# Layer 1 attention: placement of the squared queries and keys that feed the half-norm matmuls, and the operands that read them

A Trainium2 kernel in raw Bass, reviewed for correctness before it was run.

## The reference

~~~python
import numpy as np
import jax
import jax.numpy as jnp
def _softmax(x, axis=-1):
    return jax.nn.softmax(x, axis=axis)
def _gelu(x):
    return jax.nn.gelu(x, approximate=True)
def _silu(x):
    return jax.nn.silu(x)
def _sigmoid(x):
    return jax.nn.sigmoid(x)
def _layernorm(x, axis=-1, eps=1e-05):
    m = jnp.mean(x, axis=axis, keepdims=True)
    v = jnp.var(x, axis=axis, keepdims=True)
    return (x - m) / jnp.sqrt(v + eps)
def _scatter_add(tgt, idx, src, axis=0):
    return tgt.at[idx].add(src)
def _segment_sum(src, seg, n):
    return jax.ops.segment_sum(src, seg, n)
kernel_name = 'mk_gnn_preln_d2_gnn_r8_d529f2'
def setup_inputs(seed: int=0):
    np.random.seed(seed)
    _w = jnp.asarray
    def _rec_inputs():
        import jax
        import jax.numpy as jnp
        _gk = jax.random.key(seed)
        x = -0.0002117 + 1 * jax.random.normal(jax.random.fold_in(_gk, 1), (6250, 512), jnp.float32)
        src = jax.random.randint(jax.random.fold_in(_gk, 2), (100000,), 0, 6250, jnp.int32)
        dst = jnp.minimum((6250 * jax.random.uniform(jax.random.fold_in(_gk, 3), (100000,)) ** 2.0).astype(jnp.int32), 49999)
        _o = jnp.argsort(dst, stable=True)
        src = src[_o]
        dst = dst[_o]
        return (x, src, dst)
    x, src, dst = _rec_inputs()
    def _L0_gnn_setup():
        import jax, jax.numpy as jnp
        import numpy as np
        N_NODES = 6250
        N_EDGES = 200000
        N_HEADS = 8
        IN_DIM = 512
        OUT_DIM = 64
        LRELU_ALPHA = 0.2
        key = jax.random.key(seed)
        k1, k2, k3, k4, k5 = jax.random.split(key, 5)
        x = jax.random.normal(k1, (N_NODES, IN_DIM), dtype=jnp.float32)
        W = jax.random.normal(k2, (N_HEADS, IN_DIM, OUT_DIM), dtype=jnp.float32) * (1.0 / np.sqrt(IN_DIM))
        att_w = jax.random.normal(k3, (N_HEADS, 2 * OUT_DIM), dtype=jnp.float32) * (1.0 / np.sqrt(2 * OUT_DIM))
        src = jax.random.randint(k4, (N_EDGES,), 0, N_NODES, dtype=jnp.int64 if jax.config.read('jax_enable_x64') else jnp.int32).astype(jnp.int32)
        dst = jax.random.randint(k5, (N_EDGES,), 0, N_NODES, dtype=jnp.int32)
        return {'x': x, 'W': W, 'att_w': att_w, 'src': src, 'dst': dst}
    _L0_gnn_all = _L0_gnn_setup()
    _L0_gnn_in = {k: v for k, v in _L0_gnn_all.items() if k in ('W', 'att_w')}
    del _L0_gnn_all
    def _L1_gnn_setup():
        import jax, jax.numpy as jnp
        import numpy as np
        B = 32
        MAXN = 256
        HEADS = 8
        DH = 64
        M = 256
        D = 512
        EPS = 1e-05
        KEPS = 1e-06
        def _batchnorm(x, g, b):
            mu = jnp.mean(x, axis=0)
            var = jnp.mean((x - mu) ** 2, axis=0)
            return (x - mu) * jax.lax.rsqrt(var + EPS) * g + b
        def _forward(x, batch, edge_index, norm1_g, norm1_b, norm2_g, norm2_b, W_conv, b_conv, Wq, Wk, Wv, Wo, proj):
            N = x.shape[0]
            E = edge_index.shape[1]
            h = x
            xn = _batchnorm(x, norm1_g, norm1_b)
            msg = xn[edge_index[0]]
            agg = jax.ops.segment_sum(msg, edge_index[1], num_segments=N)
            deg = jax.ops.segment_sum(jnp.ones((E,), x.dtype), edge_index[1], num_segments=N)
            agg = agg / jnp.maximum(deg, 1.0)[:, None]
            conv_out = jax.nn.relu(agg @ W_conv + b_conv)
            counts = jax.ops.segment_sum(jnp.ones((N,), jnp.int32), batch, num_segments=B)
            offsets = jnp.concatenate([jnp.zeros((1,), jnp.int32), jnp.cumsum(counts)[:-1]])
            pos = jnp.arange(N, dtype=jnp.int32) - offsets[batch]
            h_dense = jnp.zeros((B, MAXN, D), x.dtype).at[batch, pos].set(h)
            mask = jnp.zeros((B, MAXN), bool).at[batch, pos].set(True)
            def heads(t, W):
                return (t @ W).reshape(B, MAXN, HEADS, DH).transpose(0, 2, 1, 3)
            q, k, v = (heads(h_dense, Wq), heads(h_dense, Wk), heads(h_dense, Wv))
            scale = DH ** (-0.25)
            def phi(t, is_query):
                t = t * scale
                u = jnp.einsum('bhnd,md->bhnm', t, proj)
                diag = 0.5 * jnp.sum(t * t, axis=-1, keepdims=True)
                if is_query:
                    m_ = jnp.max(u, axis=-1, keepdims=True)
                else:
                    m_ = jnp.max(u, axis=(-2, -1), keepdims=True)
                return jnp.exp(u - diag - jax.lax.stop_gradient(m_)) / np.sqrt(M) + KEPS
            qf = phi(q, True)
            kf = phi(k, False) * mask[:, None, :, None]
            vm = v * mask[:, None, :, None]
            kv = jnp.einsum('bhnm,bhnd->bhmd', kf, vm)
            z = 1.0 / (jnp.einsum('bhnm,bhm->bhn', qf, kf.sum(axis=2)) + KEPS)
            attn = jnp.einsum('bhnm,bhmd->bhnd', qf, kv) * z[..., None]
            attn = attn.transpose(0, 2, 1, 3).reshape(B, MAXN, D) @ Wo
            h_attn = attn[batch, pos]
            return _batchnorm(conv_out + h_attn + h, norm2_g, norm2_b)
        key = jax.random.key(seed)
        ks = jax.random.split(key, 10)
        sizes = 1024 + np.arange(B) * 131 % 1025
        N = int(sizes.sum())
        E = N * 8
        batch = jnp.asarray(np.repeat(np.arange(B), sizes), dtype=jnp.int32)
        edge_index = jax.random.randint(ks[0], (2, E), 0, N, dtype=jnp.int32)
        s = 1.0 / np.sqrt(D)
        return {'x': jax.random.normal(ks[1], (N, D), jnp.float32), 'batch': batch, 'edge_index': edge_index, 'norm1_g': jnp.ones((D,), jnp.float32), 'norm1_b': jnp.zeros((D,), jnp.float32), 'norm2_g': jnp.ones((D,), jnp.float32), 'norm2_b': jnp.zeros((D,), jnp.float32), 'W_conv': jax.random.normal(ks[2], (D, D), jnp.float32) * s, 'b_conv': jnp.zeros((D,), jnp.float32), 'Wq': jax.random.normal(ks[3], (D, D), jnp.float32) * s, 'Wk': jax.random.normal(ks[4], (D, D), jnp.float32) * s, 'Wv': jax.random.normal(ks[5], (D, D), jnp.float32) * s, 'Wo': jax.random.normal(ks[6], (D, D), jnp.float32) * s, 'proj': jax.random.normal(ks[7], (M, DH), jnp.float32)}
    _L1_gnn_all = _L1_gnn_setup()
    _L1_gnn_in = {k: v for k, v in _L1_gnn_all.items() if k in ('norm1_g', 'norm1_b', 'norm2_g', 'norm2_b', 'W_conv', 'b_conv', 'Wq', 'Wk', 'Wv', 'Wo', 'proj')}
    del _L1_gnn_all
    return {'x': x, 'src': src, 'dst': dst, 'L0_gnn_W': _L0_gnn_in['W'], 'L0_gnn_att_w': _L0_gnn_in['att_w'], 'L1_gnn_norm1_g': _L1_gnn_in['norm1_g'], 'L1_gnn_norm1_b': _L1_gnn_in['norm1_b'], 'L1_gnn_norm2_g': _L1_gnn_in['norm2_g'], 'L1_gnn_norm2_b': _L1_gnn_in['norm2_b'], 'L1_gnn_W_conv': _L1_gnn_in['W_conv'], 'L1_gnn_b_conv': _L1_gnn_in['b_conv'], 'L1_gnn_Wq': _L1_gnn_in['Wq'], 'L1_gnn_Wk': _L1_gnn_in['Wk'], 'L1_gnn_Wv': _L1_gnn_in['Wv'], 'L1_gnn_Wo': _L1_gnn_in['Wo'], 'L1_gnn_proj': _L1_gnn_in['proj']}
def reference(x, src, dst, L0_gnn_W, L0_gnn_att_w, L1_gnn_norm1_g, L1_gnn_norm1_b, L1_gnn_norm2_g, L1_gnn_norm2_b, L1_gnn_W_conv, L1_gnn_b_conv, L1_gnn_Wq, L1_gnn_Wk, L1_gnn_Wv, L1_gnn_Wo, L1_gnn_proj):
    import jax
    import jax.numpy as jnp
    def _L0_gnn_ref(x, W, att_w, src, dst):
        import jax, jax.numpy as jnp
        import numpy as np
        N_NODES = 6250
        N_EDGES = 200000
        N_HEADS = 8
        IN_DIM = 512
        OUT_DIM = 64
        LRELU_ALPHA = 0.2
        outs = []
        for h in range(N_HEADS):
            feat = x @ W[h]
            a1 = att_w[h, :OUT_DIM]
            a2 = att_w[h, OUT_DIM:]
            alpha_s = feat @ a1
            alpha_d = feat @ a2
            logit = jax.nn.leaky_relu(alpha_s[src] + alpha_d[dst], LRELU_ALPHA)
            m = jax.ops.segment_max(logit, src, num_segments=N_NODES)
            e = jnp.exp(logit - m[src])
            denom = jax.ops.segment_sum(e, src, num_segments=N_NODES)
            att = e / denom[src]
            agg = jax.ops.segment_sum(att[:, None] * feat[dst], src, num_segments=N_NODES)
            outs.append(jax.nn.relu(agg))
        return jnp.concatenate(outs, axis=1)
    def _L1_gnn_ref(x, batch, edge_index, norm1_g, norm1_b, norm2_g, norm2_b, W_conv, b_conv, Wq, Wk, Wv, Wo, proj):
        import jax, jax.numpy as jnp
        import numpy as np
        B = 32
        MAXN = 256
        HEADS = 8
        DH = 64
        M = 256
        D = 512
        EPS = 1e-05
        KEPS = 1e-06
        def _batchnorm(x, g, b):
            mu = jnp.mean(x, axis=0)
            var = jnp.mean((x - mu) ** 2, axis=0)
            return (x - mu) * jax.lax.rsqrt(var + EPS) * g + b
        def _forward(x, batch, edge_index, norm1_g, norm1_b, norm2_g, norm2_b, W_conv, b_conv, Wq, Wk, Wv, Wo, proj):
            N = x.shape[0]
            E = edge_index.shape[1]
            h = x
            xn = _batchnorm(x, norm1_g, norm1_b)
            msg = xn[edge_index[0]]
            agg = jax.ops.segment_sum(msg, edge_index[1], num_segments=N)
            deg = jax.ops.segment_sum(jnp.ones((E,), x.dtype), edge_index[1], num_segments=N)
            agg = agg / jnp.maximum(deg, 1.0)[:, None]
            conv_out = jax.nn.relu(agg @ W_conv + b_conv)
            counts = jax.ops.segment_sum(jnp.ones((N,), jnp.int32), batch, num_segments=B)
            offsets = jnp.concatenate([jnp.zeros((1,), jnp.int32), jnp.cumsum(counts)[:-1]])
            pos = jnp.arange(N, dtype=jnp.int32) - offsets[batch]
            h_dense = jnp.zeros((B, MAXN, D), x.dtype).at[batch, pos].set(h)
            mask = jnp.zeros((B, MAXN), bool).at[batch, pos].set(True)
            def heads(t, W):
                return (t @ W).reshape(B, MAXN, HEADS, DH).transpose(0, 2, 1, 3)
            q, k, v = (heads(h_dense, Wq), heads(h_dense, Wk), heads(h_dense, Wv))
            scale = DH ** (-0.25)
            def phi(t, is_query):
                t = t * scale
                u = jnp.einsum('bhnd,md->bhnm', t, proj)
                diag = 0.5 * jnp.sum(t * t, axis=-1, keepdims=True)
                if is_query:
                    m_ = jnp.max(u, axis=-1, keepdims=True)
                else:
                    m_ = jnp.max(u, axis=(-2, -1), keepdims=True)
                return jnp.exp(u - diag - jax.lax.stop_gradient(m_)) / np.sqrt(M) + KEPS
            qf = phi(q, True)
            kf = phi(k, False) * mask[:, None, :, None]
            vm = v * mask[:, None, :, None]
            kv = jnp.einsum('bhnm,bhnd->bhmd', kf, vm)
            z = 1.0 / (jnp.einsum('bhnm,bhm->bhn', qf, kf.sum(axis=2)) + KEPS)
            attn = jnp.einsum('bhnm,bhmd->bhnd', qf, kv) * z[..., None]
            attn = attn.transpose(0, 2, 1, 3).reshape(B, MAXN, D) @ Wo
            h_attn = attn[batch, pos]
            return _batchnorm(conv_out + h_attn + h, norm2_g, norm2_b)
        return _forward(x, batch, edge_index, norm1_g, norm1_b, norm2_g, norm2_b, W_conv, b_conv, Wq, Wk, Wv, Wo, proj)
    edge_index = jnp.stack([src, dst])
    batch0 = jnp.zeros((6250,), jnp.int32)
    h = jnp.maximum(_layernorm(x, axis=-1), 0.0)
    x = x + _L0_gnn_ref(h, L0_gnn_W, L0_gnn_att_w, src, dst)
    h = jnp.maximum(_layernorm(x, axis=-1), 0.0)
    x = x + _L1_gnn_ref(h, batch0, edge_index, L1_gnn_norm1_g, L1_gnn_norm1_b, L1_gnn_norm2_g, L1_gnn_norm2_b, L1_gnn_W_conv, L1_gnn_b_conv, L1_gnn_Wq, L1_gnn_Wk, L1_gnn_Wv, L1_gnn_Wo, L1_gnn_proj)
    return x
_drawn_inputs = setup_inputs
def setup_inputs(seed=0):
    import zlib
    import numpy as np
    out = dict(_drawn_inputs(seed))
    spreads = {'L1_gnn_norm1_g': (1.0, 0.2),
     'L1_gnn_norm1_b': (0.0, 0.1),
     'L1_gnn_norm2_g': (1.0, 0.2),
     'L1_gnn_norm2_b': (0.0, 0.1),
     'L1_gnn_b_conv': (0.0, 0.1)}
    factors = {'L1_gnn_Wq': 6.865,
     'L1_gnn_Wk': 7.09,
     'L1_gnn_Wv': 6.741,
     'L1_gnn_Wo': 7.141,
     'L1_gnn_proj': 8.0}
    for name, (base, spread) in spreads.items():
        noise = np.random.default_rng([zlib.crc32(name.encode()), seed]).standard_normal(out[name].shape)
        drawn = base * np.exp(spread * noise) if base else spread * noise
        out[name] = jnp.asarray(drawn.astype(out[name].dtype))
    for name, factor in factors.items():
        out[name] = (out[name] * factor).astype(out[name].dtype)
    return out
~~~

## The kernel before

This version failed with a data race:

~~~text
RaceCondition: Single-core race (core 0)
WRITE(big) without proper synchronization with prior op READ(big) which is PE instruction #4874, but this WRITE is only synchronized with PE instructions through #4866.
Prior Instruction I-8602 :  PE Matmult out=[dt.float32@psE_set:[[512, 128], [1, 512]]] in=[dt.float32@big_set+16896:[[17408, 128], [1, 512]], dt.float32@big_set+6016:[[17408, 128], [1, 128]]] start_tensor_calc=False stop_tensor_calc=True tile_size=(128, 128) tile_position=(0, 0)  update:S[att_pe]++1
Current Instruction I-2648 : ACT Activation out=[dt.float32@big_set+16896:[[17408, 128], [1, 512]]] in=[dt.float32@onehot_set+512:[[2048, 128], [1, 512]], 0, 1, 0] func=ActivationFunctionType.Square  update:S[att_act]++1
~~~

Parts that the change does not touch are left out, as marked.

~~~python
from contextlib import ExitStack
import concourse.bass as bass
from concourse import mybir
P = 128
F32 = mybir.dt.float32
BF16 = mybir.dt.bfloat16
I32 = mybir.dt.int32
I16 = mybir.dt.int16
ALU = mybir.AluOpType
ACT = mybir.ActivationFunctionType
AX_X = mybir.AxisListType.X
N = 6250
E = 100000
D = 512
KD = D // P
H, O = 8, 64
TILES = (N + P - 1) // P
LAST = N - (TILES - 1) * P
HO = O + 1
ACC_W = H * HO
ROW_W = ACC_W + H
LN_EPS = 1e-5
KEPS = 1e-6
SLOPE = 0.2
BIG = 1e30
COLS = 1024
ROW_BITS = 10
ALL_BITS = 17
EDGE_ROWS, EDGE_COLS = 125, 800
PAD_COLS = COLS - EDGE_COLS
LOT, LOT1 = 256, P
SHIFT = 13
MINOR_MASK = (1 << SHIFT) - 1
KEY_BASE = 0x20000000
NO_NODE = TILES * P + P - 1
PAD_MINOR = 7 << 10
PAD_SPAN = COLS // 4
assert N <= PAD_MINOR and 2 * (P - 1) + PAD_SPAN <= min(N, 1 << 10) and PAD_COLS <= PAD_SPAN
AD_W = 14 * D
assert EDGE_ROWS * EDGE_COLS == E and 2 * PAD_COLS >= LOT - 1 and 2 * TILES <= P and P * COLS == 1 << ALL_BITS
SB = COLS // P
LOTS = SB // 2
ROWS = -(-(E + TILES * (LOT - 1)) // COLS)
ROWS1 = -(-(E + TILES * (LOT1 - 1)) // COLS)
OFF = 128.0
BATCHES = ROWS // 2
CH = 2 * SB
LB = 2 * LOTS
HALF_W = ACC_W // 2
BIG_W = SB * D + SB // 2 * D + AD_W + 4 * COLS
assert ROWS % 2 == 0 and CH * H == P and BATCHES % 2 == 1
MAXN = 256
NT = MAXN // P
M = 256
MT = M // P
DH = 64
SCALE = DH ** -0.25
# ... lines 58 to 68 left out
def build(nc, x, src, dst, W0, att_w, norm1_g, norm1_b, norm2_g, norm2_b, W_conv, b_conv, Wq, Wk, Wv, Wo, proj, out):
    with ExitStack() as ctx:
        def sb(name, shape, dt):
            return ctx.enter_context(nc.sbuf_tensor(name, shape, dt))
        def pb(name, shape, dt):
            return ctx.enter_context(nc.psum_tensor(name, shape, dt))
        def sem(name):
            return ctx.enter_context(nc.semaphore(name))
        v, s, g, pet = nc.vector, nc.scalar, nc.gpsimd, nc.tensor
        feat_table = nc.dram_tensor("feat_table", (TILES * P, ROW_W), F32).ap()
        mask_table = nc.dram_tensor("mask_table", (P * SB * H, P), BF16).ap()
        chunk_table = nc.dram_tensor("chunk_table", (2, P * SB), BF16).ap()
        slot_nodes = nc.dram_tensor("slot_nodes", (P, COLS), BF16).ap()
        x1_table = nc.dram_tensor("x1_table", (TILES * P, D), F32).ap()
        h1_table = nc.dram_tensor("h1_table", (TILES * P, D), F32).ap()
# ... lines 84 to 150 left out
        Wprod = rows_flat[:, KD * D:2 * KD * D].rearrange("p (k h o) -> p k h o", k=KD, h=H)
        attb = oh_flat[:, 0:H * 2 * O].rearrange("p (h a o) -> p h a o", h=H, a=2)
        hbuf = ad_flat[:, 0:2 * D].rearrange("p (a d) -> p a d", a=2)
        hTbuf = ad_flat[:, 2 * D:4 * D].rearrange("p (a d) -> p a d", a=2)
# ... lines 155 to 167 left out
        psCD = pb("psCD", [P, 3 * 512], F32)
        psC, psD = psCD[:, 0:COLS], psCD[:, COLS:3 * 512]
        psE = pb("psE", [P, 512], F32)
        onehot_ps = psC[:, 0:512].bitcast(BF16)
        look_ps_of = psC[:, 512:512 + 2 * SB * 3 * H].rearrange("p (q b n h) -> p q b n h", q=2, b=SB, n=3)
        logit_ps = psC[:, 512 + 2 * SB * 3 * H:512 + 2 * SB * 3 * H + P]
        weight_ps, ends_ps, carry_ps, scale_ps = (
            [ps[:, at:at + width] for ps in (psD, psE)]
# ... lines 176 to 238 left out
        DENSE_PAIRS = TILES // 2
        CROSSINGS = 2 * (ALL_BITS - ROW_BITS)
# ... lines 241 to 256 left out
        ROW_PARTS = ((1, 4), (5, 5), (6, 6), (7, 7), (8, 8), (9, 9), (10, 10))
        HALF = len(ROW_PARTS)
        ORDER = [item for n in range(HALF) for item in (("rows", n), ("A", n))]
        ORDER += [item for n in range(CROSSINGS - HALF) for item in (("B", n), ("A", HALF + n))]
        ORDER += [("B", n) for n in range(CROSSINGS - HALF, CROSSINGS)]
        EARLY_CROSSINGS = [item for item in ORDER[:2 * CROSSINGS] if item[0] != "rows"]
        assert EARLY_CROSSINGS[-1] == ("A", CROSSINGS - 1)
        DENSE_AT = (2, 4, 4, 2, 4, 2, 4) + (1, 3, 3, 1, 3, 0, 3, 3, 0, 3, 3, 0, 1, 0)
# ... lines 265 to 296 left out
        ADD_CREDIT = 2
        LOT1_CREDIT, ADD1_CREDIT = 3 * SB, 3
        RING_CREDIT = 2 * LB
        OWN = LB - 2
        RUN_STEPS, CARRY_STEPS, TOP_STEPS = 4, 6, 7
        head_cols = acc_flat.rearrange("p (t h w) -> p t h w", t=TILES, w=HO)
        class Batch:
# ... lines 304 to 307 left out
            def __call__(self, per, plus):
                return self.c * per + plus if self.i is None else self.i * (2 * per) + (self.c * per + plus)
            def pair(self, per, plus):
                return self.c // 2 * per + plus if self.i is None else self.i * per + (self.c // 2 * per + plus)
        def batch(n):
            return Batch(None, n)
# ... lines 314 to 342 left out
        QUADS = TILES // 4
# ... lines 344 to 430 left out
        def layer0_scalar(act, link, links):
# ... lines 432 to 448 left out
            def weigh_late(b, a):
                act.wait_ge(late_known, b(1, 1))
                for u in (2 * a, 2 * a + 1):
                    for h in range(H):
                        part = ring[:, b.k, u, h * HO:(h + 1) * HO]
                        at = (u - 2 * OWN) * H + h
                        ins = s.activation(part, part, ACT.Copy, scale=late_weights[:, at:at + 1])
                    ins.then_inc(late_weighted, 1)
            def feed(b, this=None):
# ... lines 458 to 486 left out
                weigh_late(batch(BATCHES - 1), a)
            act.wait_ge(moments, 1)
            s.activation(stat[:, 2, :], var1, ACT.Sqrt, bias=small[:, 0:1]).then_inc(var1_ready, 1)
            act.wait_ge(rstd1_ready, 1)
            def make_h1(target, t):
                return s.activation(target, acc[:, bass.ds(t, 1), 0:D].rearrange("p a d -> p (a d)"), ACT.Relu,
                                    scale=stat[:, 3, bass.ds(t, 1)], bias=stat[:, 1, bass.ds(t, 1)])
            def square_h1(q):
                s.activation(hsq[:, q, :], hout[:, q, :], ACT.Square).then_inc(squared, 1)
            for q in range(4):
                make_h1(hout[:, q, :], q).then_inc(h1_ready, 1)
                act.wait_ge(h1_ready, q + 1)
                square_h1(q)
            for n in range(NT):
                make_h1(hA[:, n, :], n).then_inc(hA_ready, 1)
            def make_quads(first, last):
                with act.Fori(first, last) as i:
                    for q in range(4):
                        act.wait_ge(h_summed, i * 4 + (q - 3))
                        act.wait_ge(h1_stored[q], i * 16)
                        act.sem_inc(hold, 1)
                        make_h1(hout[:, q, :], i * 4 + q).then_inc(h1_ready, 1)
                        act.wait_ge(h1_ready, i * 4 + (q + 1))
                        act.wait_ge(sq_summed, i * 4 + (q - 3))
                        act.sem_inc(hold, 1)
                        square_h1(q)
            done = SACT.done
            make_quads(1, 3)
            SPE.wait(act, "hT")
            done(s.copy(hT.rearrange("p k n -> p (k n)"), psC[:, :]), "hT")
            SPE.wait(act, "projT")
            done(s.copy(projT, psE[:, 0:M]), "projT")
            make_quads(3, 6)
            SPE.wait(act, "qT")
            done(s.mul(qT.rearrange("p k n -> p (k n)"), psC[:, :], SCALE), "qT")
            make_quads(6, 9)
            SPE.wait(act, "kT")
            done(s.mul(kT.rearrange("p k n -> p (k n)"), psC[:, :], SCALE), "kT")
            SACT.wait(act, "kT")
            s.activation(q_squares, qT, ACT.Square)
            s.activation(k_squares[0], kT[:, 0:2, :], ACT.Square)
            done(s.activation(k_squares[1], kT[:, 2:4, :], ACT.Square), "sq")
            make_quads(9, QUADS)
            act.wait_ge(h_summed, TILES - 4)
            act.wait_ge(h1_stored[0], 16 * QUADS)
            act.sem_inc(hold, 1)
            make_h1(hout[:, 0, :], TILES - 1).then_inc(h1_ready, 1)
            act.wait_ge(h1_ready, TILES)
            act.wait_ge(sq_summed, TILES - 4)
            square_h1(0)
            layer1_scalar(act, link, links, put_indices)
        def layer0_vector(dve, link, links):
            def make_onehotT(b, q):
                dve.wait_ge(row_loaded[q], b(16, 16))
                wait_count(dve, turned_ps, b(2, q - 1))
                v.tensor_scalar(onehotT[q], nodes_all[:, q, :], iota_col[:, 0:1], None,
                                ALU.is_equal).then_inc(onehotT_ready, 1)
            def scan_runs(b, start):
                forward, backward = start
                ins = v.tensor_tensor_scan(runs[:, 0, :], breaks[:, b.k, 0:P], logit, forward, ALU.add, ALU.max)
                then = v.tensor_tensor_scan(runs[:, 1, :], breaks[:, b.k, 1:P + 1][:, ::-1], logit[:, ::-1], backward,
                                            ALU.add, ALU.max)
                return ins, then
            def local_runs(b):
                dve.wait_ge(masks_in[b.k], b.pair(32, 32))
                dve.wait_ge(logit_kept, b(1, 1))
                v.scalar_tensor_tensor(logit, logit, SLOPE, logit, ALU.mult, ALU.max).then_inc(run_step, 1)
                dve.wait_ge(run_step, b(RUN_STEPS, 1))
                for ins in scan_runs(b, (-BIG, -BIG)):
                    ins.then_inc(run_step, 1)
                dve.wait_ge(run_step, b(RUN_STEPS, 3))
                v.tensor_tensor(ends, chunk_of[:, :, :], runs[:, :, P - 1:P].broadcast_to([P, 2, CH]),
                                ALU.mult).then_inc(run_step, 1)
            def carry_runs(b):
                continues, passes = chunk_marks[0:H, b.k, 0, :], chunk_marks[0:H, b.k, 1, :]
                now, last = running[0:H, b.k, :], running[0:H, 1 - b.k, CH:CH + 1]
                v.tensor_copy(now[:, 0:1], last).then_inc(carry_step, 1)
                dve.wait_ge(ends_done, b(1, 1))
                v.tensor_tensor(first_in[0:H, :], ends_ps[b.k][0:H, CH:2 * CH], continues, ALU.add).then_inc(carry_step, 1)
                dve.wait_ge(carry_step, b(CARRY_STEPS, 1))
                v.tensor_tensor_scan(now[:, 1:CH + 1], passes, ends_ps[b.k][0:H, 0:CH], now[:, 0:1], ALU.add,
# ... lines 568 to 618 left out
            def pass_batch(this, nxt):
                aft = nxt.ahead(1) if nxt else None
                if this:
                    tiles = load_tiles(dve, tileA, this(2, 0))
# ... lines 623 to 731 left out
        def layer0_tensor(pe):
            def look_up(b, q, tiles):
# ... lines 734 to 737 left out
                for u in range(SB):
                    ins = pet.matmul(look_ps_of[:, q, u, :, :].rearrange("p n h -> p (n h)"),
                                     onehotT[q][:, u * P:(u + 1) * P],
                                     look[:, bass.ds(tiles[u // 2], 1), :, :].rearrange("p a n h -> p (a n h)"),
                                     start=True, stop=True)
                ins.then_inc(look_ps, 1)
            def turn_onehot(b, q):
                wait_count(pe, onehot_ready, b(2, q))
                for u in range(SB):
                    ins = pet.transpose(onehot_ps[:, u * P:(u + 1) * P], onehotT[q][:, u * P:(u + 1) * P], ident_b)
                ins.then_inc(turned_ps, 1)
            def turn_logits(b):
# ... lines 750 to 769 left out
            def lot(b, a):
# ... lines 771 to 773 left out
                if a < OWN:
                    pe.wait_ge(weighted, b(OWN, a + 1))
                else:
                    pe.wait_ge(late_weighted, b(2 * (LB - OWN), 2 * (a + 1 - OWN)))
                pe.wait_ge(lot_added, b(LB, a + ADD_CREDIT - 1))
# ... lines 779 to 798 left out
                    if a == 4:
                        sum_ends(nxt)
                        turn_onehot(nxt, 1)
                    if a == 5:
                        spread_carries(nxt)
                    if a == 6:
                        for q in range(2):
                            look_up(aft, q, tiles[q])
                        spread_factors(nxt)
                        turn_weights(nxt)
            pe.wait_ge(look_ready, 1)
            for q in range(2):
                look_up(batch(0), q, load_tiles(pe, tileA, q))
            pass_batch(None, batch(0))
            with pe.Fori(0, BATCHES // 2) as i:
                for c in range(2):
                    pass_batch(Batch(i, c), Batch(i, c + 1))
            pass_batch(batch(BATCHES - 1), None)
            layer1_tensor(pe)
        def blocks(flat_view):
            return flat_view.rearrange("p (k d) -> p k d", k=KD)
        Wc_s = blocks(ad_flat[:, 0:KD * D])
        Wq_s = blocks(ad_flat[:, 4 * D:8 * D])
        Wk_s = blocks(ad_flat[:, 8 * D:12 * D])
        Wv_s = blocks(wk[:, :, :].rearrange("p a c -> p (a c)"))
        Wo_s = blocks(keys[:, :, :].rearrange("p a c -> p (a c)"))
        proj_s = rows2_flat[:, 0:2 * MT * DH].rearrange("p (t u d) -> p t u d", t=MT, u=2)
        projT = rows2_flat[:, 256:256 + M]
        ones_mat = onehotT0[:, :].bitcast(F32)[:, 0:P]
        SCRATCH = 28 * ACC_W
        at = [SCRATCH]
        def scratch(width):
            at[0] += width
            assert at[0] <= TILES * ACC_W
            return acc_flat[:, at[0] - width:at[0]]
        attnT = scratch(KD * MAXN).rearrange("p (k n) -> p k n", k=KD)
        hT = rows2_flat[:, 2 * D:2 * D + KD * MAXN].rearrange("p (k n) -> p k n", k=KD)
        qT = nodes_all[:, :, :].rearrange("p q c -> p (q c)").bitcast(F32).rearrange("p (j n) -> p j n", j=KD)
        kT = oh_flat[:, 0:KD * MAXN].rearrange("p (j n) -> p j n", j=KD)
        q_squares = oh_flat[:, 1024:1024 + KD * MAXN].rearrange("p (j n) -> p j n", j=KD)
        k_squares = [half_of[:, :].bitcast(F32).rearrange("p (j n) -> p j n", j=2) for half_of in onehotT]
        values = scratch(NT * H * (DH + 1)).rearrange("p (t h d) -> p t h d", t=NT, h=H)
        uk = scratch(H * NT * M).rearrange("p (h t m) -> p h t m", h=H, t=NT)
        qfT = scratch(2 * MT * MAXN).rearrange("p (q t n) -> p q t n", q=2, t=MT)
        kvs = scratch(2 * MT * (DH + 1)).rearrange("p (q t d) -> p q t d", q=2, t=MT)
        SELECT_AT = at[0]
        select_last = scratch(P)
        qf = oh_flat[:, 1024:2048].rearrange("p (q t m) -> p q t m", q=2, t=NT)
        attn = oh_flat[:, 0:NT * D].rearrange("p (t d) -> p t d", t=NT)
        look_f32 = look_flat.bitcast(F32)
        hA = look_f32[:, 0:NT * D].rearrange("p (t d) -> p t d", t=NT)
        hattn = hA
        dg = small[:, 16:48]
        mxk = small[:, 48:56]
        mxq = small[:, 56:72]
        bias_k = stat[:, 0, 0:16]
        bias_q = stat[:, 0, 16:32]
        km8 = stat[:, 2, 0:1]
        kmd = stat[:, 2, 8:16]
        zden = stat[:, 2, 16:20]
        Wqkv_loaded = sem("Wqkv_loaded")
        proj_loaded = sem("proj_loaded")
        Wo_loaded = sem("Wo_loaded")
        Wc_loaded = sem("Wc_loaded")
        vec_loaded = sem("vec_loaded")
        bc_loaded = sem("bc_loaded")
        hs = range(H)
        SPE = Steps(sem("att_pe"), ["hT", "projT", "qT", "kT", "v0", "v1", "diag"] + [f"uk{h}" for h in hs] +
                    ["kmT", "kmB", "uq0", "uq1", "kv0"] +
                    [n for h in hs for n in [f"qfT{h}"] + ([f"uq{h + 2}"] if h < H - 2 else []) +
                     ([f"kv{h + 1}"] if h < H - 1 else []) + [f"at{h}"]] + ["aT", "wo", "last"])
        SACT = Steps(sem("att_act"), ["hT", "projT", "qT", "kT", "sq"] + [f"uk{h}" for h in hs] + [f"ek{h}" for h in hs] +
                     ["eq0", "eq1"] + [n for h in hs for n in [f"qfT{h}"] + ([f"eq{h + 2}"] if h < H - 2 else [])] +
                     ["aT", "wo"])
        SDVE = Steps(sem("att_dve"), ["ones", "v0", "v1", "diag", "sel", "ones_mat"] + [f"mk{h}" for h in range(4)] +
                     ["sums"] + [f"mk{h}" for h in range(4, H)] +
                     ["km", "kmd", "bk", "mq0", "bq0", "kf0", "mq1", "bq1", "kv0", "qf0"] +
                     [n for h in hs for n in ([f"kf{h + 1}"] if h < H - 1 else []) +
                      ([f"mq{h + 2}", f"bq{h + 2}"] if h < H - 2 else []) +
                      ([f"kv{h + 1}", f"qf{h + 1}"] if h < H - 1 else []) +
                      [f"zd{h}", f"zr{h}", f"at{h}"]] + ["hat0", "hat1"])
        colsum = stat[:, 1, 0:8]
        vecs = alphas[:, :, :].rearrange("p t c -> p (t c)")
        g1c, b1c = vecs[:, 0:KD], vecs[:, 4:4 + KD]
        mean_c, var_c, scale_c, shift_c, sd_c = (vecs[:, 8 + 4 * n:12 + 4 * n] for n in range(5))
        shift_rows, bias_rows = (ad_flat[:, (4 + n) * D:(5 + n) * D] for n in range(2))
        shift_wide = rows2_flat[:, D:D + KD * P].rearrange("p (k m) -> p k m", k=KD)
        y_ps = psB[:, :].rearrange("p (q d) -> p q d", q=2)
        bn1_sd = sem("bn1_sd")
        bn1_step = sem("bn1_step")
        SHIFT_ROW = 9
        bn1_shift = sem("bn1_shift")
# ... lines 891 to 894 left out
        CYCLE = 2 * RING1
        assert RING1 == 3
        class Row:
            def __init__(self, i, c):
                self.i, self.c, self.q, self.place = i, c, c % 2, c % RING1
            def __call__(self, per, plus):
                return self.c * per + plus if self.i is None else self.i * (CYCLE * per) + (self.c * per + plus)
            def turn(self, per, plus):
                n = self.c // RING1
                return n * per + plus if self.i is None else self.i * (2 * per) + (n * per + plus)
            def ahead(self, n):
                return Row(self.i, self.c + n)
        def lot1_sums(r, b):
            return (psA, psB, psC)[(r.c * SB + b) % 3]
        def each_row(engine, first, do):
            turns = ROWS1 // CYCLE
            for c in range(first, CYCLE if first else 0):
                do(Row(None, c))
            with engine.Fori(1 if first else 0, turns) as i:
                for c in range(CYCLE):
                    do(Row(i, c))
# ... lines 916 to 925 left out
        aggT = rowsf[:, 4 * D:6 * D].rearrange("p (q d) -> p q d", q=2)
        ysq = oh_flat[:, 0:2 * D].rearrange("p (q d) -> p q d", q=2)
        ysum, ysum2 = oh_flat[:, 2 * D:3 * D], oh_flat[:, 3 * D:4 * D]
        rdeg = stat[:, 3, :]
        indc = stat[:, 1, :]
# ... lines 931 to 952 left out
        obuf = rowsf[:, 4 * D:8 * D].rearrange("p (q d) -> p q d", q=4)
        tbuf = oh_flat[:, 0:4 * D].rearrange("p (q d) -> p q d", q=4)
        def w_by_block(w):
            return w.rearrange("(k p) d -> p k d", p=P)
# ... lines 957 to 968 left out
        def layer1_sync(sp):
# ... lines 970 to 973 left out
            sp.dma_start(Wc_s, w_by_block(W_conv)).then_inc(Wc_loaded, 16)
            SPE.wait(sp, "kT")
            sp.dma_start(bias_rows, row_of(b_conv).broadcast_to([P, D])).then_inc(bc_loaded, 16)
            SPE.wait(sp, "wo")
# ... lines 978 to 1008 left out
        def layer1_gpsimd(pool):
# ... lines 1010 to 1013 left out
            pool.wait_ge(colsum_ps, 1)
            SPE.wait(pool, "kT")
            pool.sem_inc(hold, 1)
            def gather_row(r):
# ... lines 1018 to 1063 left out
        def layer1_scalar(act, link, links, put_indices):
# ... lines 1065 to 1090 left out
            for h in hs:
                SPE.wait(act, f"qfT{h}")
                if h >= 2:
                    SPE.wait(act, f"at{h - 2}")
                done(s.copy(qfT[:, h % 2, :, :].rearrange("p t n -> p (t n)"), psC[:, h % 2 * 512:h % 2 * 512 + 512]), f"qfT{h}")
                if h < H - 2:
                    exp_q(h + 2)
# ... lines 1098 to 1107 left out
            def turn_out(t, q, first=False):
                act.wait_ge(aggT_ps, t + 1)
                if not first:
                    act.wait_ge(conv_ps, t - 1)
                s.copy(aggT[:, q, :], psC[:, q * 512:(q + 1) * 512]).then_inc(aggT_ready, 1)
            def keep_y(t, q, first=False):
                act.wait_ge(y_ready, t + 1)
# ... lines 1115 to 1117 left out
                s.activation(ysq[:, q, :], acc[:, bass.ds(t, 1), 0:D].rearrange("p a d -> p (a d)"),
                             ACT.Square).then_inc(y_kept, 1)
            turn_out(0, 0, True)
            turn_out(1, 1, True)
# ... lines 1122 to 1131 left out
        def layer1_vector(dve, link, links):
# ... lines 1133 to 1139 left out
            SPE.wait(dve, "diag")
            done(v.tensor_copy(dg, psC[:, 512:544]), "diag")
            done(v.tensor_copy(select_last, ident[:, P - 1:P].broadcast_to([P, P])), "sel")
            done(v.memset(ones_mat, 1.0), "ones_mat")
# ... lines 1144 to 1156 left out
            dve.wait_ge(colsum_ps, 1)
            done(v.tensor_copy(colsum, psC[:, 0:8]), "sums")
            dve.wait_ge(vec_loaded, 32)
            SDVE.wait(dve, "sums")
# ... lines 1161 to 1173 left out
            SPE.wait(dve, "kmT")
            done(v.tensor_reduce(km8[0:H, :], psC[0:H, 0:P], AX_X, ALU.max), "km")
            SDVE.wait(dve, "km")
            done(v.tensor_scalar(kmd[0:H, :], ident[0:H, 0:H], km8[0:H, :], None, ALU.mult), "kmd")
            SPE.wait(dve, "kmB")
            done(v.scalar_tensor_tensor(bias_k.rearrange("p (h t) -> p h t", t=NT),
                                        psC[:, 512:512 + H].unsqueeze(2).broadcast_to([P, H, NT]), -1.0,
                                        dg[:, 16:32].rearrange("p (h t) -> p h t", t=NT), ALU.mult, ALU.subtract), "bk")
            def max_q(h):
# ... lines 1183 to 1227 left out
            node_numbers = psD[:, 0:P]
            step(v.memset(acc_flat[:, SCRATCH + KD * MAXN:SELECT_AT], 0.0))
            link(v.tensor_copy(tile_of_chunk, tileB))
            link(v.tensor_copy(node_numbers, iota_row[:, :]))
# ... lines 1232 to 1240 left out
            SPE.wait(dve, "wo")
            step(v.memset(acc_flat[:, SCRATCH:SCRATCH + KD * MAXN], 0.0))
            SPE.wait(dve, "last")
            step(v.memset(acc_flat[:, SELECT_AT:], 0.0))
# ... lines 1245 to 1316 left out
                                ALU.mult).then_inc(scaled, 1)
                dve.wait_ge(scaled, t + 1)
                v.tensor_tensor(tbuf[:, q, :], tbuf[:, q, :], shift_ps2, ALU.add).then_inc(shifted, 1)
            for q in range(4):
                finish(q, q, True)
            with dve.Fori(1, QUADS) as i:
                for q in range(4):
                    finish(i * 4 + q, q)
            finish(TILES - 1, 0)
        def layer1_tensor(pe):
            done = SPE.done
            pe.sem_inc(lot1_ps, LOT1_CREDIT)
            pe.wait_ge(hA_ready, NT)
            for k in range(KD):
                for t in range(NT):
                    ins = pet.transpose(psC[:, k * MAXN + t * P:k * MAXN + (t + 1) * P], hA[:, t, k * P:(k + 1) * P], ident)
            done(ins, "hT")
            pe.wait_ge(proj_loaded, 32)
            for t in range(MT):
                ins = pet.transpose(psE[:, t * P:(t + 1) * P], proj_s[:, t, :, :].rearrange("p u d -> p (u d)"), ident)
            done(ins, "projT")
            SACT.wait(pe, "hT")
            pe.wait_ge(Wqkv_loaded, 48)
            for w, name in ((Wq_s, "qT"), (Wk_s, "kT")):
                if name == "kT":
                    SACT.wait(pe, "qT")
                for j in range(KD):
                    for k in range(KD):
                        ins = pet.matmul(psC[:, j * MAXN:(j + 1) * MAXN], w[:, k, j * P:(j + 1) * P], hT[:, k, :],
                                         start=(k == 0), stop=(k == KD - 1))
                done(ins, name)
            SACT.wait(pe, "projT")
            for t, ps in enumerate((psD, psE)):
                for k in range(KD):
                    ins = pet.matmul(ps[:, :], hT[:, k, t * P:(t + 1) * P], Wv_s[:, k, :], start=(k == 0), stop=(k == KD - 1))
                done(ins, f"v{t}")
            SACT.wait(pe, "sq")
            for n in range(2):
                for j in range(KD):
                    part = q_squares[:, j, :] if n == 0 else k_squares[j // 2][:, j % 2, :]
                    for t in range(NT):
                        c = 512 + n * 16 + 4 * j + t
                        ins = pet.matmul(psC[:, c:c + 3:2], part[:, t * P:(t + 1) * P], half[:, :], start=True, stop=True)
            done(ins, "diag")
            pe.wait_ge(sums_out, 2)
            def half_bank(h):
                return (psA, psB)[h // 2 % 2][:, h % 2 * 512:h % 2 * 512 + 512]
            def features(tT, h, name):
                j, o = h // 2, DH * (h % 2)
                for t in range(NT):
                    ins = pet.matmul(half_bank(h)[:, t * M:(t + 1) * M], tT[o:o + DH, j, t * P:(t + 1) * P],
                                     projT[o:o + DH, :], start=True, stop=True)
                done(ins, f"{name}{h}")
            for h in hs:
                if h == 4:
                    for k in range(2 * KD):
                        ins = pet.matmul(psC[:, k:k + 1], (hsum, hsqsum)[k // KD][:, (k % KD) * P:(k % KD + 1) * P],
                                         ones[:, 0:1], start=True, stop=True)
                    ins.then_inc(colsum_ps, 1)
                if h >= 4:
                    SACT.wait(pe, f"uk{h - 4}")
                features(kT, h, "uk")
            pe.wait_ge(bn1_shift, 1)
            pe.wait_ge(Wc_loaded, 16)
            SDVE.wait(pe, "v1")
            for k in range(KD):
                ins = pet.matmul(psE[:, :], shift_wide[:, k, :], Wc_s[:, k, :], start=(k == 0), stop=(k == KD - 1))
            ins.then_inc(bn1_ps, 1)
            SDVE.wait(pe, f"mk{H - 1}")
            done(pet.transpose(psC[0:H, 0:P], mxk, ident), "kmT")
            SDVE.wait(pe, "kmd")
            done(pet.matmul(psC[:, 512:512 + H], ones_mat[0:H, :], kmd[0:H, :], start=True, stop=True), "kmB")
            SACT.wait(pe, f"uk{H - 1}")
            def sum_kv(h):
                SDVE.wait(pe, f"kf{h}")
                SDVE.wait(pe, f"kv{h - 1}" if h >= 1 else "diag")
                for mt in range(MT):
                    c = h % 2 * 256 + mt * (DH + 1)
                    for t in range(NT):
                        ins = pet.matmul(psD[:, c:c + DH + 1], uk[:, h, t, mt * P:(mt + 1) * P], values[:, t, h, :],
                                         start=(t == 0), stop=(t == NT - 1))
                done(ins, f"kv{h}")
            features(qT, 0, "uq")
            features(qT, 1, "uq")
            sum_kv(0)
            for h in hs:
                SDVE.wait(pe, f"qf{h}")
                if h >= 2:
                    SACT.wait(pe, f"qfT{h - 2}")
                else:
                    SDVE.wait(pe, "bk")
                for mt in range(MT):
                    for t in range(NT):
                        c = h % 2 * 512 + mt * MAXN + t * P
                        ins = pet.transpose(psC[:, c:c + P], qf[:, h % 2, t, mt * P:(mt + 1) * P], ident)
                done(ins, f"qfT{h}")
                if h < H - 2:
                    if h + 2 >= 4:
                        SACT.wait(pe, f"eq{h - 2}")
                    features(qT, h + 2, "uq")
                if h < H - 1:
                    sum_kv(h + 1)
                SACT.wait(pe, f"qfT{h}")
                SDVE.wait(pe, f"kv{h}")
                if h >= 1:
                    SDVE.wait(pe, f"at{h - 1}")
                else:
                    pe.wait_ge(bn1_step, SHIFT_ROW)
                for t in range(NT):
# ... lines 1426 to 1432 left out
            for k in range(KD):
                for t in range(NT):
                    ins = pet.transpose(psA[:, k * MAXN + t * P:k * MAXN + (t + 1) * P], attn[:, t, k * P:(k + 1) * P], ident)
            done(ins, "aT")
            SACT.wait(pe, "aT")
# ... lines 1438 to 1456 left out
            def turn(t, q, first=False):
# ... lines 1458 to 1460 left out
                for k in range(KD):
                    ins = pet.transpose(psC[:, q * 512 + k * P:q * 512 + (k + 1) * P], aggn[:, q, k * P:(k + 1) * P], ident)
                ins.then_inc(aggT_ps, 1)
            def convolve(t, q, first=False):
# ... lines 1465 to 1485 left out
        N_CONST = 13
        @block.sync
        def _(sp):
# ... lines 1489 to 1508 left out
            sp.wait_ge(fields, 1)
            sp.dma_start(slot_nodes, oh_flat.bitcast(BF16)[:, 0:COLS]).then_inc(slots_stored, 16)
            sp.wait_ge(masks_ready, 2)
            copies = mask_table.rearrange("(r b h) p -> r b h p", b=SB, h=H)
# ... lines 1513 to 1518 left out
        def _(pool):
# ... lines 1520 to 1527 left out
            const(g.affine_select(out=ident, in_=ident, compare_op=ALU.not_equal, fill=1.0, base=0,
                                  pattern=[[-1, P]], channel_multiplier=1))
            const(g.iota(part[:, 0:1], [[0, 1]], base=0, channel_multiplier=1))
            const(g.iota(iota_pad[:, :], [[1, PAD_COLS]], base=0, channel_multiplier=0,
                         allow_small_or_imprecise_dtypes=True))
# ... lines 1533 to 1545 left out
        def _(act):
# ... lines 1547 to 1573 left out
            for t in range(TILES):
                if t >= 2:
                    act.wait_ge(act_link, links[0] - 1)
                s.activation(junk[:, t % 2, :], acc[:, t, 0:D], ACT.Square, bias=stat[:, 1, t:t + 1],
                             accum_out=stat[:, 2, t:t + 1]).then_inc(act_link, 1)
                links[0] += 1
# ... lines 1580 to 1585 left out
            def copy_hT(t, q, first=False):
                act.wait_ge(hT_ps, t + 1)
                if not first:
                    act.wait_ge(feat_ps, t - 1)
                s.copy(hTbuf[:, q, :], psC[:, 0:D]).then_inc(hT_ready, 1)
            def copy_feat(t, q, stores):
                act.wait_ge(feat_ps, t + 1)
# ... lines 1593 to 1621 left out
        def _(dve):
# ... lines 1623 to 1628 left out
            v.memset(ones[:, :], 1.0).then_inc(dve_link, 1)
            v.memset(half[:, :], 0.0).then_inc(dve_link, 1)
            v.tensor_copy(ident_b, ident).then_inc(dve_link, 1)
            links[0] += 3
            dve.wait_ge(dve_link, links[0])
            for u in range(2):
                link(v.memset(half[u * DH:(u + 1) * DH, u:u + 1], 0.5))
            link(v.tensor_scalar(part[:, 2:3], part[:, 0:1], 1, None, ALU.logical_shift_right))
            link(v.tensor_scalar(part[:, 3:4], part[:, 0:1], 1, None, ALU.bitwise_and))
            link(v.tensor_tensor(part[:, 1:2], part[:, 0:1], part[:, 2:3], ALU.bitwise_xor))
            link(v.tensor_scalar(signi[:, 0:1], part[:, 0:1], 1, None, ALU.bitwise_and))
            for k in range(ALL_BITS - ROW_BITS):
                link(v.tensor_scalar(signi[:, k + 1:k + 2], part[:, 1:2], k, 1, ALU.logical_shift_right, ALU.bitwise_and))
            link(v.tensor_scalar(signs[:, :], signi[:, :], -2.0, 1.0, ALU.mult, ALU.add))
            link(v.tensor_scalar(padc[:, 0:1], part[:, 3:4], float(PAD_COLS), None, ALU.mult))
            link(v.tensor_scalar(padc[:, 1:2], part[:, 2:3], float(P), float(P - 1 - NO_NODE), ALU.mult, ALU.add))
            link(v.tensor_scalar(iota_pad[:, :], iota_pad[:, :], padc[:, 0:1], None, ALU.add))
            link(v.tensor_scalar(pad_keys[:, :], pad_keys[:, :], KEY_BASE, None, ALU.bitwise_or))
# ... lines 1647 to 1700 left out
            def stage(srt, j, mirror, source, target):
                dve.wait_ge(srt.step, srt.steps)
                def halves(buf):
                    w = buf.rearrange("p (n two h) -> p n two h", two=2, h=1 << j)
                    return w[:, :, 0, :], (w[:, :, 1, ::-1] if mirror else w[:, :, 1, :])
                (a, b), (low, high) = halves(source), halves(target)
                if source is srt.ps:
# ... lines 1708 to 1728 left out
            def sort_crossed(srt, n):
                m = ROW_BITS + 1 + n // 2
                assert srt.plan[n] == (srt.steps, srt.at), (srt.plan[n], srt.steps, srt.at)
                dve.wait_ge(srt.turned, n + 1)
                for i, j in enumerate(range(ROW_BITS - 1, -1, -1) if n % 2 else range(m - ROW_BITS - 1, -1, -1)):
                    stage(srt, j, False, srt.ps if i == 0 else srt.bufs[:, srt.at, :], srt.bufs[:, srt.at ^ 1, :])
                if n % 2 and m < ALL_BITS:
# ... lines 1736 to 1744 left out
            def slot_fields(sorted_keys, other, minor_t, node_t, tile_t, turns, first):
# ... lines 1746 to 1756 left out
                if first:
                    dve.wait_ge(Wa_ready, 1)
                    v.tensor_copy(oh_flat.bitcast(BF16)[:, 0:COLS], wk2).then_inc(fields, 1)
                    link(v.tensor_tensor(joined[:, 1:COLS], segment[:, 1:COLS], segment[:, 0:COLS - 1], ALU.is_equal))
                    dve.wait_ge(row_joined, 1)
# ... lines 1762 to 1903 left out
_INS = ['x', 'src', 'dst', 'L0_gnn_W', 'L0_gnn_att_w', 'L1_gnn_norm1_g', 'L1_gnn_norm1_b', 'L1_gnn_norm2_g',
        'L1_gnn_norm2_b', 'L1_gnn_W_conv', 'L1_gnn_b_conv', 'L1_gnn_Wq', 'L1_gnn_Wk', 'L1_gnn_Wv', 'L1_gnn_Wo',
        'L1_gnn_proj']
def kernel(**inputs):
# ... lines 1908 to 1913 left out
    for name in _INS:
        a = _np.ascontiguousarray(inputs[name])
        arrays[f"in_{name}_dram"] = a
        args.append(nc.dram_tensor(f"in_{name}_dram", a.shape, _mybir.dt.from_np(a.dtype), kind="ExternalInput").ap())
    args.append(nc.dram_tensor("out_0_dram", (N, D), _mybir.dt.float32, kind="ExternalOutput").ap())
# ... lines 1919 to 1922 left out
~~~

## The change

The Performer features need half the squared norm of every scaled query and key. ScalarE squares `qT` and `kT`, and TensorE sums each head's 64 rows by a matmul against the two-column `half` matrix. The change moves the squared keys out of the two one-hot buffers, the second of which lies on bytes that TensorE still reads as the value weights, into the buffer of the first 256 nodes' features, `hA`, which has already been transposed into `hT`. Both square buffers become flat 1024-column views, so one activation covers each and the matmuls slice them by one offset.

~~~diff
--- before.py
+++ after.py
@@ -522,11 +522,10 @@
             make_quads(6, 9)
             SPE.wait(act, "kT")
             done(s.mul(kT.rearrange("p k n -> p (k n)"), psC[:, :], SCALE), "kT")
             SACT.wait(act, "kT")
-            s.activation(q_squares, qT, ACT.Square)
-            s.activation(k_squares[0], kT[:, 0:2, :], ACT.Square)
-            done(s.activation(k_squares[1], kT[:, 2:4, :], ACT.Square), "sq")
+            s.activation(q_squares, qT.rearrange("p j n -> p (j n)"), ACT.Square)
+            done(s.activation(k_squares, kT.rearrange("p j n -> p (j n)"), ACT.Square), "sq")
             make_quads(9, QUADS)
             act.wait_ge(h_summed, TILES - 4)
             act.wait_ge(h1_stored[0], 16 * QUADS)
             act.sem_inc(hold, 1)
@@ -834,10 +833,9 @@
         attnT = scratch(KD * MAXN).rearrange("p (k n) -> p k n", k=KD)
         hT = rows2_flat[:, 2 * D:2 * D + KD * MAXN].rearrange("p (k n) -> p k n", k=KD)
         qT = nodes_all[:, :, :].rearrange("p q c -> p (q c)").bitcast(F32).rearrange("p (j n) -> p j n", j=KD)
         kT = oh_flat[:, 0:KD * MAXN].rearrange("p (j n) -> p j n", j=KD)
-        q_squares = oh_flat[:, 1024:1024 + KD * MAXN].rearrange("p (j n) -> p j n", j=KD)
-        k_squares = [half_of[:, :].bitcast(F32).rearrange("p (j n) -> p j n", j=2) for half_of in onehotT]
+        q_squares = oh_flat[:, 1024:1024 + KD * MAXN]
         values = scratch(NT * H * (DH + 1)).rearrange("p (t h d) -> p t h d", t=NT, h=H)
         uk = scratch(H * NT * M).rearrange("p (h t m) -> p h t m", h=H, t=NT)
         qfT = scratch(2 * MT * MAXN).rearrange("p (q t n) -> p q t n", q=2, t=MT)
         kvs = scratch(2 * MT * (DH + 1)).rearrange("p (q t d) -> p q t d", q=2, t=MT)
@@ -847,8 +845,9 @@
         attn = oh_flat[:, 0:NT * D].rearrange("p (t d) -> p t d", t=NT)
         look_f32 = look_flat.bitcast(F32)
         hA = look_f32[:, 0:NT * D].rearrange("p (t d) -> p t d", t=NT)
         hattn = hA
+        k_squares = hA.rearrange("p t d -> p (t d)")
         dg = small[:, 16:48]
         mxk = small[:, 48:56]
         mxq = small[:, 56:72]
         bias_k = stat[:, 0, 0:16]
@@ -1352,12 +1351,13 @@
                 done(ins, f"v{t}")
             SACT.wait(pe, "sq")
             for n in range(2):
                 for j in range(KD):
-                    part = q_squares[:, j, :] if n == 0 else k_squares[j // 2][:, j % 2, :]
                     for t in range(NT):
                         c = 512 + n * 16 + 4 * j + t
-                        ins = pet.matmul(psC[:, c:c + 3:2], part[:, t * P:(t + 1) * P], half[:, :], start=True, stop=True)
+                        at = j * MAXN + t * P
+                        ins = pet.matmul(psC[:, c:c + 3:2], (q_squares, k_squares)[n][:, at:at + P], half[:, :],
+                                         start=True, stop=True)
             done(ins, "diag")
             pe.wait_ge(sums_out, 2)
             def half_bank(h):
                 return (psA, psB)[h // 2 % 2][:, h % 2 * 512:h % 2 * 512 + 512]
~~~

## The check

The check is the build for the chip, then a run in the instruction-level simulator with its race detector on. The run must end, and the outputs must be finite and agree with the reference within bounds. The ways it can end:

A. it passes
B. a data race: two accesses to the same memory (SBUF, PSUM or DRAM) that nothing orders, a PSUM bank conflict among them
C. a semaphore race: a wait that different increments can meet, or an increment or clear that is not ordered with a wait and can change what the wait sees
D. deadlock or hang: instructions wait on each other for ever, whether the build finds the cycle, the simulator stops, or the run times out
E. NaN or inf turns up in an output or on the way
F. wrong values: finite, but they differ from the reference by more than the check allows
G. a read of memory that was never written or still holds another tile's data, or an access out of bounds
H. the build refuses the kernel: no space, an operand or instruction that the hardware rules do not allow, or a check of the builder such as low-precision accumulation
I. the chip stops the program with an error

## The review, before the run

**The old race.** The reported bytes are `big+16896`, the last 512 columns of the 17408-column `big`. They are `Wv_s[:, 3, :]` and also the second one-hot buffer. ScalarE was ordered only after PE #4866, the end of "kT". The eight value matmuls follow as #4867 to #4874. The new `k_squares` is in `look_flat`, so ScalarE no longer writes over `Wv_s`. `q_squares` keeps its place at `oh_flat[:, 1024:2048]`, and its write came before the reported one without complaint.

**The new home, `hA` (look_f32 columns 0 to 1023).**
- Earlier writer: ScalarE, `make_h1(hA[:, n, :], n).then_inc(hA_ready, 1)`. PE waits `hA_ready >= NT`, and ScalarE later waits on PE. The second write is therefore ordered after the first.
- Earlier reader: the PE transposes that end in `done(ins, "hT")`. ScalarE passes `SPE.wait(act, "hT")` and `SPE.wait(act, "kT")` before the squares. Safe.
- New reader: the diag matmuls, after `SACT.wait(pe, "sq")`. "sq" is attached to the second square, and ScalarE works in order, so it covers `q_squares` too.
- Next writer: `hattn`, at the ScalarE step "wo" and then at the DVE steps "hat0" and "hat1". These come after the attention steps, which depend on PE work issued after "diag". Safe.
- Other tenants: `hout` and `hsq` are live while `hA` holds features, so they cannot share its bytes.

**ScalarE's inputs.** `SACT.wait(act, "kT")` orders the squares after the copy that writes `kT`. `qT` was written earlier on the same engine and is covered by the same wait.

**Indexing.** `at = j * MAXN + t * P` addresses the same 128 columns as the former `[:, j, t*P:(t+1)*P]`. The last slice is 896 to 1024, inside the buffer. Output columns `c` and `c+2`, with `c = 512 + n*16 + 4*j + t`, give `n*16 + 2*head + t` for heads 2j and 2j+1. That matches `dg[:, 16:32]` read as `(h t)`. The local `at` shadows the list used by `scratch`, but only inside `layer1_tensor`; `SELECT_AT` is taken outside.

**PSUM.** Diag writes the second bank of `psC`. ScalarE's kT copy out of it precedes "sq". DVE copies `psC[:, 512:544]` after `SPE.wait(dve, "diag")`. The column sums go to the first bank. "kmB" reuses the second bank only after `SDVE.wait(pe, "kmd")`. Each diag matmul is a complete group, so bits cleared by a neighbour's start do no harm.

**Counts and deadlock.** No step is added or removed. "sq" is still signalled once, and no new wait appears.

**Legality.** The same flattening of `qT` and `kT` is already used for their copies, and the operands remain fp32 in SBUF. `ones_mat` still lies in the first one-hot buffer and is still set after "diag".

**Numerics.** The squares and the 0.5 weights are unchanged. With the enlarged weights the half norms are near 90, so most exponentials fall far below `KEPS`.

**Least trusted place.** `hattn = hA` is either plain reuse or an in-place sum that still needs the features of tiles 0 and 1. In the second case `k_squares` would destroy the residual for 256 nodes and give wrong values. The "hat" lines are not shown. The name follows the reference's `h_attn`, which excludes `h`, and `h1_table` offers a separate source for the residual, so reuse is likelier. The other exposure is the code after "sq", which the failing run may never have reached: its hidden lines could hold another unordered pair.

Chances: A 0.71, B 0.12, C 0.02, D 0.03, E 0.02, F 0.07, G 0.01, H 0.01, I 0.01.

Forecast: A

## The result

The version passed the check.

## Why

**The failed run decides where the fault was.** `big_set` is 17408 columns wide, so `big_set+16896` with 512 columns is its tail. The race text shows PE #4874 reading those columns as the moving operand and updating `att_pe` with `stop_tensor_calc=True`. `KD` is 4, so "v0" and "v1" have four matmuls each. If #4866 is the last "kT" matmul, #4867 to #4874 are those eight, and #4874 is the last of "v1". The writer is the activation that reads `onehot_set+512`, which is `kT[:, 2:4, :]`, so it is the old `k_squares[1]`. ScalarE had waited for "kT" only, and the value matmuls come after "kT" in TensorE's program.

**The new place.** `k_squares` is now `hA`, that is `look_f32[:, 0:1024]`.
- The last readers of the features in `hA` are the transposes that end in `done(ins, "hT")`. They precede "kT" in TensorE's program, and ScalarE runs `SPE.wait(act, "kT")` before the squares. The wait that was too weak for `Wv_s` is strong enough here.
- The features were written by ScalarE itself. TensorE passed `pe.wait_ge(hA_ready, NT)` before the transposes, so those writes are finished.
- The new readers wait with `SACT.wait(pe, "sq")`. "sq" hangs on the second activation, so it covers `q_squares` as well.
- The next named tenant is `hattn = hA`, at "wo" at the end of `SACT` and then at "hat0" and "hat1" at the end of `SDVE`. Had the value matmuls' other input been chosen as the home, at `rows2_flat[:, 2 * D:...]`, the squares would have raced with the same eight matmuls (not run).

**ScalarE's own order.** `SACT.wait(act, "kT")` stands between the copy that writes `kT` and the activations that read it. Moving `done(..., "sq")` to the first activation would have left `k_squares` unguarded (not run).

**Indexing.** `at = j * MAXN + t * P` runs from 0 to 768 + 128 = 896, and the slice ends at 1024, the width of both views. It picks the same 128 columns as the old three-dimensional form. The output columns `c` and `c + 2` give 32 columns, 512 to 543, which `v.tensor_copy(dg, psC[:, 512:544])` takes after "diag". The local `at` does not rebind the list that `scratch` uses.

**PSUM.** Each diag matmul has `start=True, stop=True`. By the PSUM page of the Trainium skill, a starting matmul clears status bits over the bank but leaves the data, so the 16 matmuls do not spoil each other's columns. ScalarE's copy of `psC` into `kT` finished before "sq".

**What the evidence does not settle.** The value comparison hardly tests the diag numbers. With the factors in `setup_inputs`, the half norms come to roughly 94 for queries and 100 for keys by estimate. Every query exponent is at most minus its own half norm, so typically about minus 94 or lower, and its exponential vanishes beside `KEPS`. Finite but misplaced squares might pass as well (not run), so the indexing rests on the arithmetic above. The passing race detector shows that no access to those columns of `look_flat` is unordered with the squares; a properly ordered write between "sq" and "diag" would not be reported, and the left-out lines cannot be checked for one. That the two "hat" steps do not need the old features is suggested by the passing values, not by a printed line. Keeping the old buffers and waiting for "v1" in ScalarE would also have ordered the reported pair (not run).

## On a chip

No chip run is shown. The order of the squares against TensorE rests on semaphore waits in the code and not on timing. The diag matmuls all start their own group, so by the PSUM page of the Trainium skill they do not depend on status bits left by an earlier kernel; the numeric agreement on a chip is left open.

## The review in hindsight

The forecast was right. The step that decided it was reading the race text as a matter of place: the bytes were `Wv_s[:, 3, :]`, and ScalarE was ordered only through "kT". The review then checked that the same "kT" wait suffices for `hA`, whose readers end at "hT".

Two steps were weaker than they looked. For other tenants it argued that buffers "are live while `hA` holds features, so they cannot share its bytes". That covers only tensors already live then. The change lengthens the life of these columns to "diag", so a tensor first written between "hT" and "diag" was the case to ask about. No printed line shows one, and the run reported no race; an ordered write there would not be a race.

Under numerics it said "most exponentials fall far below `KEPS`" and stopped there. The consequence is that a pass says little about the diag values, which makes its index check the main support for them.

Its least trusted place, the possible in-place sum in `hattn`, was a fair doubt, and the passing run answers it as far as the check can see.

## What to carry to other kernels

When a buffer is moved to cure a race, list the earlier readers and writers of the new bytes and find the last one in each engine's program order; a wait that was too early for the old place may be late enough for the new one. Then follow the new bytes forward to their next writer, because the move lengthens their life. Ask as well whether the test inputs let the result depend on the moved data; if a constant swamps it, a pass says little about the values, and the index arithmetic has to be checked by hand.
